# A change to a kernel

A Trainium2 kernel in Tile for eight cores. Each change is traced through the code before it is run; then its result is given, and at the end why.

## The reference

~~~python
import numpy as np
import jax
import jax.numpy as jnp
def _softmax(x, axis=-1):
    return jax.nn.softmax(x, axis=axis)
def _gelu(x):
    return jax.nn.gelu(x, approximate=True)
def _silu(x):
    return jax.nn.silu(x)
def _sigmoid(x):
    return jax.nn.sigmoid(x)
def _layernorm(x, axis=-1, eps=1e-05):
    m = jnp.mean(x, axis=axis, keepdims=True)
    v = jnp.var(x, axis=axis, keepdims=True)
    return (x - m) / jnp.sqrt(v + eps)
def _scatter_add(tgt, idx, src, axis=0):
    return tgt.at[idx].add(src)
def _segment_sum(src, seg, n):
    return jax.ops.segment_sum(src, seg, n)
kernel_name = 'mk_macaron_d1_jaxref_r8_4bf8b1'
def setup_float32(seed: int=0):
    np.random.seed(seed)
    _w = jnp.asarray
    def _L0_attn_setup():
        import jax, jax.numpy as jnp
        import numpy as np
        B, T, D = (4, 256, 256)
        H = 16
        HD = D // H
        key = jax.random.key(0)
        ks = jax.random.split(key, 10)
        s = 0.02
        return {'x': jax.random.normal(ks[0], (B, T, D), dtype=jnp.float32), 'Wq': jax.random.normal(ks[1], (D, D), dtype=jnp.float32) * s, 'bq': jnp.zeros((D,), dtype=jnp.float32), 'Wk': jax.random.normal(ks[2], (D, D), dtype=jnp.float32) * s, 'bk': jnp.zeros((D,), dtype=jnp.float32), 'Wv': jax.random.normal(ks[3], (D, D), dtype=jnp.float32) * s, 'bv': jnp.zeros((D,), dtype=jnp.float32), 'Wo': jax.random.normal(ks[4], (D, D), dtype=jnp.float32) * s, 'bo': jnp.zeros((D,), dtype=jnp.float32)}
    _L0_attn_in = _L0_attn_setup()
    def _L0_ffn_setup():
        import jax, jax.numpy as jnp
        import numpy as np
        GOLDEN_CENTER = 1.0 / np.e
        GOLDEN_LOWER = 0.5 - np.log(4.0 / 3.0)
        GOLDEN_UPPER = 0.5
        def _golden_weights(x, Wr, temperature):
            inh = jax.nn.sigmoid(x @ Wr / temperature)
            in_zone = (inh >= GOLDEN_LOWER) & (inh <= GOLDEN_UPPER)
            distance = jnp.abs(inh - GOLDEN_CENTER)
            weights = jnp.exp(-distance / 0.1) * in_zone.astype(x.dtype)
            wsum = jnp.sum(weights, axis=-1, keepdims=True)
            no_expert = wsum < 1e-08
            fb = jnp.exp(-distance / 0.3)
            _, top2 = jax.lax.top_k(fb, 2)
            fb_mask = jnp.sum(jax.nn.one_hot(top2, weights.shape[-1], dtype=x.dtype), axis=-2)
            fb_w = fb * fb_mask
            fb_w = fb_w / jnp.maximum(jnp.sum(fb_w, axis=-1, keepdims=True), 1e-08)
            weights = jnp.where(no_expert, fb_w, weights)
            weights = weights / jnp.maximum(jnp.sum(weights, axis=-1, keepdims=True), 1e-08)
            return weights
        key = jax.random.key(0)
        ks = jax.random.split(key, 5)
        B, T, D, E, F = (2, 256, 256, 8, 256)
        s_in = 1.0 / np.sqrt(D)
        s_f = 1.0 / np.sqrt(F)
        return {'x': jax.random.normal(ks[0], (B, T, D), dtype=jnp.float32), 'Wg': jax.random.normal(ks[1], (E, D, F), dtype=jnp.float32) * s_in, 'Wu': jax.random.normal(ks[2], (E, D, F), dtype=jnp.float32) * s_in, 'Wd': jax.random.normal(ks[3], (E, F, D), dtype=jnp.float32) * s_f, 'Wr': jax.random.normal(ks[4], (D, E), dtype=jnp.float32) * s_in, 'temperature': jnp.ones((1,), dtype=jnp.float32)}
    _L0_ffn_in = _L0_ffn_setup()
    _d = {'L0_attn_x': _L0_attn_in['x'], 'L0_attn_Wq': _L0_attn_in['Wq'], 'L0_attn_bq': _L0_attn_in['bq'], 'L0_attn_Wk': _L0_attn_in['Wk'], 'L0_attn_bk': _L0_attn_in['bk'], 'L0_attn_Wv': _L0_attn_in['Wv'], 'L0_attn_bv': _L0_attn_in['bv'], 'L0_attn_Wo': _L0_attn_in['Wo'], 'L0_attn_bo': _L0_attn_in['bo'], 'L0_ffn_Wg': _L0_ffn_in['Wg'], 'L0_ffn_Wu': _L0_ffn_in['Wu'], 'L0_ffn_Wd': _L0_ffn_in['Wd'], 'L0_ffn_Wr': _L0_ffn_in['Wr'], 'L0_ffn_temperature': _L0_ffn_in['temperature']}
    _x0 = _d['L0_attn_x']
    _d['L0_attn_x'] = jax.random.normal(jax.random.fold_in(jax.random.key(0), 1), (4, 512, 256), dtype=_x0.dtype)
    del _x0
    return _d
def reference_float32(L0_attn_x, L0_attn_Wq, L0_attn_bq, L0_attn_Wk, L0_attn_bk, L0_attn_Wv, L0_attn_bv, L0_attn_Wo, L0_attn_bo, L0_ffn_Wg, L0_ffn_Wu, L0_ffn_Wd, L0_ffn_Wr, L0_ffn_temperature):
    def _L0_attn_ref(x, Wq, bq, Wk, bk, Wv, bv, Wo, bo):
        import jax, jax.numpy as jnp
        import numpy as np
        B, T, D = (4, 256, 256)
        H = 16
        HD = D // H
        b, t, _ = x.shape
        def split_heads(y):
            return y.reshape(b, t, H, HD).transpose(0, 2, 1, 3)
        q = split_heads(x @ Wq.T + bq)
        k = split_heads(x @ Wk.T + bk)
        v = split_heads(x @ Wv.T + bv)
        scale = 1.0 / jnp.sqrt(jnp.float32(HD))
        scores = jnp.einsum('bhqd,bhkd->bhqk', q, k) * scale
        causal = jnp.triu(jnp.ones((t, t), dtype=bool), k=1)
        scores = jnp.where(causal, -jnp.inf, scores)
        attn = jax.nn.softmax(scores, axis=-1)
        ctx = jnp.einsum('bhqk,bhkd->bhqd', attn, v)
        ctx = ctx.transpose(0, 2, 1, 3).reshape(b, t, D)
        return ctx @ Wo.T + bo
    def _L0_ffn_ref(x, Wg, Wu, Wd, Wr, temperature):
        import jax, jax.numpy as jnp
        import numpy as np
        GOLDEN_CENTER = 1.0 / np.e
        GOLDEN_LOWER = 0.5 - np.log(4.0 / 3.0)
        GOLDEN_UPPER = 0.5
        def _golden_weights(x, Wr, temperature):
            inh = jax.nn.sigmoid(x @ Wr / temperature)
            in_zone = (inh >= GOLDEN_LOWER) & (inh <= GOLDEN_UPPER)
            distance = jnp.abs(inh - GOLDEN_CENTER)
            weights = jnp.exp(-distance / 0.1) * in_zone.astype(x.dtype)
            wsum = jnp.sum(weights, axis=-1, keepdims=True)
            no_expert = wsum < 1e-08
            fb = jnp.exp(-distance / 0.3)
            _, top2 = jax.lax.top_k(fb, 2)
            fb_mask = jnp.sum(jax.nn.one_hot(top2, weights.shape[-1], dtype=x.dtype), axis=-2)
            fb_w = fb * fb_mask
            fb_w = fb_w / jnp.maximum(jnp.sum(fb_w, axis=-1, keepdims=True), 1e-08)
            weights = jnp.where(no_expert, fb_w, weights)
            weights = weights / jnp.maximum(jnp.sum(weights, axis=-1, keepdims=True), 1e-08)
            return weights
        weights = _golden_weights(x, Wr, temperature)
        gate = jnp.einsum('btd,edf->betf', x, Wg)
        up = jnp.einsum('btd,edf->betf', x, Wu)
        h = jax.nn.silu(gate) * up
        e_out = jnp.einsum('betf,efd->betd', h, Wd)
        out = jnp.einsum('bte,betd->btd', weights, e_out)
        return out
    x = L0_attn_x
    x = x + 0.5 * _L0_ffn_ref(_layernorm(x, axis=-1), L0_ffn_Wg, L0_ffn_Wu, L0_ffn_Wd, L0_ffn_Wr, L0_ffn_temperature)
    x = x + _L0_attn_ref(_layernorm(x, axis=-1), L0_attn_Wq, L0_attn_bq, L0_attn_Wk, L0_attn_bk, L0_attn_Wv, L0_attn_bv, L0_attn_Wo, L0_attn_bo)
    x = x + 0.5 * _L0_ffn_ref(_layernorm(x, axis=-1), L0_ffn_Wg, L0_ffn_Wu, L0_ffn_Wd, L0_ffn_Wr, L0_ffn_temperature)
    return x
_drawn_inputs = setup_float32
def setup_float32(seed=0):
    import zlib
    import numpy as np
    out = dict(_drawn_inputs(seed))
    spreads = {'L0_attn_bq': (0.0, 0.8),
     'L0_attn_bk': (0.0, 0.8),
     'L0_attn_bv': (0.0, 0.1),
     'L0_attn_bo': (0.0, 0.1)}
    factors = {'L0_attn_Wq': 8.0, 'L0_attn_Wk': 8.0, 'L0_attn_Wv': 3.303}
    for name, (base, spread) in spreads.items():
        noise = np.random.default_rng([zlib.crc32(name.encode()), seed]).standard_normal(out[name].shape)
        drawn = base * np.exp(spread * noise) if base else spread * noise
        out[name] = jnp.asarray(drawn.astype(out[name].dtype))
    for name, factor in factors.items():
        out[name] = (out[name] * factor).astype(out[name].dtype)
    return out
def setup_inputs():
    return {k: jnp.asarray(v).astype(jnp.bfloat16) for k, v in setup_float32(0).items()}
def reference(**inputs):
    out = reference_float32(**{k: v.astype(jnp.float32) for k, v in inputs.items()})
    return jax.tree.map(lambda v: v.astype(jnp.bfloat16), out)
~~~

## The kernel

This version passes the check below.

~~~python
import numpy as np
import concourse.bass as bass
import concourse.tile as tile
from concourse import mybir
from concourse.libnrt import (
    TRN2_NUM_CORES_PER_NODE,
    PhysicalAddress,
    get_dma_mask_from_physical,
    logical_to_physical_core_id,
)
from concourse.masks import make_identity
BF = mybir.dt.bfloat16
F32 = mybir.dt.float32
ALU = mybir.AluOpType
ACT = mybir.ActivationFunctionType
AX = mybir.AxisListType
POOL = mybir.EngineType.Pool
P = 128
D = 256
E = 8
F = 256
H = 16
HD = 16
LN_EPS = 1e-5
G_CENTER = float(1.0 / np.e)
G_LOWER = float(0.5 - np.log(4.0 / 3.0))
G_UPPER = 0.5
CHIP = list(range(8))
LNEXP = "natural_log_exp_and_others"
SILU = "silu_and_others"
BIG = 1e30
SC = float(1.0 / np.sqrt(HD))
def input_shard_spec():
    return {
        "L0_attn_x": (("core_a", "core_b"), "hbm", None),
        "L0_attn_Wq": ("hbm", None),
        "L0_attn_Wk": ("hbm", None),
        "L0_attn_Wv": ("hbm", None),
        "L0_attn_bq": ("hbm",),
        "L0_attn_bk": ("hbm",),
        "L0_attn_bv": ("hbm",),
    }
def _route(arm, rank):
    lg = arm.logical - arm.logical % 8 + rank
    slot = arm.node_id_4
    dst = logical_to_physical_core_id(lg % TRN2_NUM_CORES_PER_NODE, slot & 1, trn_type="TRN2")
    pa = PhysicalAddress.from_phys(dst)
    mask = get_dma_mask_from_physical(arm.pa.phys, dst)
    return pa, mask
def _phys_tables_equal():
    n = TRN2_NUM_CORES_PER_NODE
    a = [logical_to_physical_core_id(i, 0, trn_type="TRN2") for i in range(n)]
    b = [logical_to_physical_core_id(i, 1, trn_type="TRN2") for i in range(n)]
    return a == b
def _n_engines(mask):
    return bin(mask).count("1")
def kernel(tc: tile.TileContext, ins: dict, outs: list) -> None:
    nc = tc.nc
    n_arms = TRN2_NUM_CORES_PER_NODE if _phys_tables_equal() else 4 * TRN2_NUM_CORES_PER_NODE
    with (
        tc.sbuf_pool(name="const", bufs=1) as cp,
        tc.sbuf_pool(name="work", bufs=2) as wp,
        tc.psum_pool(name="ps", bufs=4) as pp,
    ):
        xall = [cp.tile([P, 2, 2, P], BF, name=f"xall{b}") for b in range(2)]
        xc = [cp.tile([P, 2, P], BF, name=f"xc{b}") for b in range(2)]
        gath = [cp.tile([P, 8, D], BF, name=f"gath{b}") for b in range(2)]
        shared = [t[:] for t in xall + xc + gath]
        with tc.collective(replica_groups=[CHIP], shared_outs=shared, sems=7) as cc:
            with tc.manual_schedule(engines={mybir.EngineType.PE}):
                Kernel(tc, ins, outs[0], n_arms, cp, wp, pp, xall, xc, gath, cc).run()
class Kernel:
    def __init__(self, tc, ins, out, n_arms, cp, wp, pp, xall, xc, gath, cc):
        self.tc, self.nc, self.ins, self.out, self.n_arms = tc, tc.nc, ins, out, n_arms
        self.cp, self.wp, self.pp = cp, wp, pp
        self.xall, self.xc, self.gath, self.cc = xall, xc, gath, cc
        self.n_routers = 0
        self.chain = None
    def s_slot(self, shape, dt=F32):
        return self.pp.tile(shape, dt, name="s", tag="s", bufs=4)
    def t_slot(self, shape, dt=F32):
        return self.pp.tile(shape, dt, name="t", tag="t", bufs=3)
    def c_slot(self, shape, dt=F32):
        return self.pp.tile(shape, dt, name="c", tag="c", bufs=1)
    def mm(self, o, l, r, start, stop=True):
        self.nc.tensor.matmul(o, l, r, start=start, stop=stop, skip_group_check=True)
    def warm(self, n, cols=512):
        if n:
            w = self.t_slot([P, 512])
            for _ in range(n):
                self.mm(w[:, 0:cols], self.ones[:, 0:P], self.ones[:, 0:cols], True)
    def order(self, ins, after):
        if after is not None:
            self.tc.add_manual_dep(
                ins.ins,
                after.ins.name,
                mybir.DependencyInfo(mybir.DependencyClass.NoSync, mybir.DependencyReason.DATA),
                reason="engine order",
            )
    def table(self, name, after=None):
        self.order(self.nc.scalar.preload_act_table_set(name), after)
    def setup(self):
        nc, cp, ins = self.nc, self.cp, self.ins
        xa = self.xa = cp.tile([P, 2, D], BF, name="xa")
        nc.sync.dma_start(out=xa[:], in_=ins["L0_attn_x"][0].rearrange("(n p) d -> p n d", p=P))
        wr = self.wr = cp.tile([P, 2, E], BF, name="wr")
        nc.scalar.dma_start(out=wr[:], in_=ins["L0_ffn_Wr"][:, :].rearrange("(c p) e -> p c e", p=P))
        temp = self.temp = cp.tile([P, 1], BF, name="temp")
        nc.scalar.dma_start(out=temp[:], in_=ins["L0_ffn_temperature"][:].unsqueeze(0).broadcast_to([P, 1]))
        ones = self.ones = cp.tile([P, 512], BF, name="ones")
        nc.vector.memset(ones[:], 1.0)
        eps = self.eps = cp.tile([P, 1], F32, name="eps")
        nc.vector.memset(eps[:], LN_EPS)
        half = self.half = cp.tile([P, 1], F32, name="half")
        nc.vector.memset(half[:], -0.5)
        self.table(LNEXP)
        dbias = self.dbias = cp.tile([P, 1], F32, name="dbias")
        nc.vector.memset(dbias[:], (0.5 - G_CENTER) / 0.6)
        ident = self.ident = cp.tile([P, P], BF, name="ident")
        make_identity(nc, ident[:])
        self.fbvs = [cp.tile([P, nb, 14], F32, name=f"fbv{nb}{i}") for i, nb in enumerate((2, 2))]
        for t in self.fbvs:
            for i in range(6):
                nc.gpsimd.memset(t[:, :, 8 + i : 9 + i], -1.0 - i)
        wg = self.wg = cp.tile([P, E, 2, F], BF, name="wg")
        wu = self.wu = cp.tile([P, E, 2, F], BF, name="wu")
        wd = self.wd = cp.tile([P, E, 2, D], BF, name="wd")
        src = {
            "g": (wg, ins["L0_ffn_Wg"][:, :, :].rearrange("e (c p) f -> p e c f", p=P)),
            "u": (wu, ins["L0_ffn_Wu"][:, :, :].rearrange("e (c p) f -> p e c f", p=P)),
            "d": (wd, ins["L0_ffn_Wd"][:, :, :].rearrange("e (c p) f -> p e c f", p=P)),
        }
        def load(k, p):
            t, a = src[k]
            for e in (2 * p, 2 * p + 1):
                nc.sync.dma_start(out=t[:, e], in_=a[:, e])
        for p in range(2):
            load("g", p)
            load("u", p)
        self.bqk = cp.tile([P, 2, 8, 32], BF, name="bqk")
        nc.gpsimd.memset(self.bqk[:], 0.0)
        nc.gpsimd.memset(self.bqk[0:1, 1, :, HD : HD + 1], 1.0)
        self.bo = cp.tile([P, D], BF, name="bo")
        nc.gpsimd.memset(self.bo[:], 0.0)
        for i, k in enumerate("qk"):
            nc.gpsimd.dma_start(
                out=self.bqk[0:1, i, :, 0:HD], in_=ins[f"L0_attn_b{k}"][:].rearrange("(h d) -> h d", d=HD).unsqueeze(0)
            )
        self.boT = cp.tile([P, 2], BF, name="boT")
        nc.gpsimd.dma_start(out=self.boT[:], in_=ins["L0_attn_bo"][:].rearrange("(c p) -> p c", p=P))
        nc.gpsimd.dma_start(out=self.bo[0:1, :], in_=ins["L0_attn_bo"][:].unsqueeze(0))
        self.bvT = cp.tile([P, 1], BF, name="bvT")
        nc.gpsimd.dma_start(out=self.bvT[:], in_=ins["L0_attn_bv"][:].unsqueeze(1))
        self.wraw = {}
        for p in range(2, 4):
            load("g", p)
            load("u", p)
        for k in "qkv":
            w = cp.tile([P, D], BF, name=f"wraw_{k}")
            nc.sync.dma_start(out=w[:], in_=ins[f"L0_attn_W{k}"][:, :])
            self.wraw[k] = w
        w = self.wraw["o"] = cp.tile([P, 2, D], BF, name="wraw_o")
        nc.sync.dma_start(out=w[:], in_=ins["L0_attn_Wo"][:, :].rearrange("(c p) i -> p c i", p=P))
        for p in range(4):
            load("d", p)
        self.pid_sp = nc.sync.snap(nc.sync.partition_id())
    def setup_late(self):
        nc, cp = self.nc, self.cp
        self.negq = cp.tile([P, 2, P], BF, name="negq")
        self.cap = cp.tile([P, 2, P], BF, name="cap")
        for t, sgn, keep, fill in ((self.negq, 1, 0.0, -BIG), (self.cap, -1, BIG, 0.0)):
            nc.gpsimd.memset(t[:], keep)
            nc.gpsimd.affine_select(
                out=t[:],
                in_=t[:],
                pattern=[[0, 2], [-sgn, P]],
                compare_op=ALU.is_ge,
                fill=fill,
                base=0,
                channel_multiplier=sgn,
            )
        self.va = cp.tile([P, 4, 8, HD + 1], BF, name="va")
        nc.gpsimd.memset(self.va[:, :, :, HD : HD + 1], 1.0)
        self.ex = [cp.tile([P, n, 4, 32], BF, name=f"ex{i}") for i, n in enumerate((1, 1, 2, 2, 2))]
        for t in self.ex:
            nc.gpsimd.memset(t[:], 0.0)
        self.wqk = cp.tile([P, 2, 2, 8, 32], BF, name="wqk")
        nc.gpsimd.memset(self.wqk[:], 0.0)
    def ln_stats(self, src, mv):
        st = self.wp.tile([P, 6], F32, name="st")
        self.nc.vector.bn_stats(st[:], src)
        return lambda: self.nc.vector.bn_aggr(mv, st[:])
    def ln_rstd(self, mv, rs):
        nc = self.nc
        lv = self.wp.tile([P, 1], F32, name="lv")
        nc.scalar.activation(lv[:], mv[:, 1:2], ACT.Ln, bias=self.eps[:], scale=1.0)
        self.last_exp = nc.scalar.activation(rs, lv[:], ACT.Exp, scale=-0.5)
    def ln_rstd_pool(self, mv, rs):
        nc = self.nc
        lv = self.wp.tile([P, 1], F32, name="lv")
        nc.gpsimd.tensor_tensor(lv[:], mv[:, 1:2], self.eps[:], ALU.add)
        nc.gpsimd.tensor_tensor(rs, lv[:], self.half[:], ALU.pow)
    def ln_norm(self, src, mv, rs):
        xn = self.wp.tile([P, D], BF, name="xn")
        self.nc.vector.tensor_scalar(xn[:], src, mv[:, 0:1], rs, ALU.subtract, ALU.mult)
        return xn
    def ln_b(self, xn, xnT):
        self.ln_t(xn, xnT)()
    def ln_t(self, xn, xnT, slot=None, copy=None):
        nc = self.nc
        pt = (slot or self.t_slot)([P, 2 * P], BF)
        for c in range(2):
            nc.tensor.transpose(pt[:, c * P : (c + 1) * P], xn[:, c * P : (c + 1) * P], self.ident[:])
        return lambda: (copy or nc.vector.tensor_copy)(xnT, pt[:])
    def router(self, lgs, mv, rs):
        nc = self.nc
        nb = 2
        k = f"_{self.n_routers}"
        fbv = self.fbvs[self.n_routers]
        self.n_routers += 1
        def tile(shape, name, dt=F32):
            return self.cp.tile(shape, dt, name=name + k)
        t = tile([P, nb, E], "t_lg")
        rsi = tile([P, nb], "rsi")
        for b in range(nb):
            nc.vector.scalar_tensor_tensor(t[:, b, :], self.sneg[:], mv[:, b, 0:1], lgs[b](), ALU.mult, ALU.add)
            yield
        nc.vector.tensor_scalar(rsi[:], rs[:], self.invt[:], None, ALU.mult)
        yield
        th = tile([P, nb, E], "th")
        for b in range(nb):
            nc.scalar.activation(th[:, b, :], t[:, b, :], ACT.Tanh, scale=rsi[:, b : b + 1])
        dist = tile([P, nb, E], "dist")
        nc.scalar.activation(dist[:], th[:], ACT.Abs, bias=self.dbias[:], scale=0.5 / 0.6)
        nc.scalar.activation(dist[:], dist[:], ACT.Tanh)
        yield
        zone = tile([P, nb, E], "zone")
        nc.vector.tensor_scalar(zone[:], th[:], 2.0 * G_LOWER - 1.0, None, ALU.is_ge)
        nc.vector.scalar_tensor_tensor(zone[:], th[:], 2.0 * G_UPPER - 1.0, zone[:], ALU.is_le, ALU.mult)
        fb = fbv[:, :, 0:8]
        ex = tile([P, nb, E], "ex")
        nc.vector.tensor_scalar(ex[:], dist[:], 1.0, None, ALU.add)
        nc.vector.reciprocal(ex[:], ex[:])
        nc.vector.tensor_scalar(fb, ex[:], 2.0, -1.0, ALU.mult, ALU.add)
        yield
        rep = tile([P, nb, 8], "rep")
        hit = tile([P, nb, 14], "hit")
        nc.vector.tensor_tensor(ex[:], fb, fb, ALU.mult)
        for b in range(nb):
            nc.vector.max(rep[:, b, :], fb[:, b, :])
        nc.vector.tensor_tensor(ex[:], ex[:], fb, ALU.mult)
        two = tile([P, nb], "two")
        nc.vector.tensor_tensor(two[:], rep[:, :, 0], rep[:, :, 1], ALU.add)
        nc.vector.tensor_copy(rep[:, :, 2:8], fbv[:, :, 8:14])
        wz = tile([P, nb, E], "wz")
        ws = tile([P, nb], "ws")
        nc.vector.tensor_tensor(wz[:], ex[:], zone[:], ALU.mult)
        for b in range(nb):
            nc.vector.match_replace(hit[:, b, :], rep[:, b, :], fbv[:, b, :], -9.0)
        nc.vector.tensor_reduce(ws[:], wz[:], AX.X, ALU.add)
        sel = tile([P, nb, E], "sel")
        nc.vector.scalar_tensor_tensor(sel[:], hit[:, :, 0:8], -8.0, fb, ALU.is_lt, ALU.mult)
        none = tile([P, nb], "none")
        nc.vector.tensor_scalar(none[:], ws[:], 1e-8, None, ALU.is_lt)
        nc.vector.scalar_tensor_tensor(two[:], ws[:], 1e-8, two[:], ALU.is_lt, ALU.mult)
        for b in range(nb):
            nc.vector.scalar_tensor_tensor(
                wz[:, b, :], sel[:, b, :], none[:, b : b + 1], wz[:, b, :], ALU.mult, ALU.add
            )
        nc.vector.tensor_tensor(ws[:], ws[:], two[:], ALU.add)
        nc.vector.tensor_scalar(ws[:], ws[:], 1e-8, 2.0, ALU.max, ALU.mult)
        nc.vector.reciprocal(ws[:], ws[:])
        wt = tile([P, nb, E], "wt", BF)
        self.chain = nc.vector.tensor_tensor(wt[:], wz[:], ws[:].unsqueeze(2).broadcast_to([P, nb, E]), ALU.mult)
        yield wt
    def spread(self, wt, wb, b, i):
        nc = self.nc
        for g in range(2):
            pw = self.s_slot([P, 4, P])
            for e in range(4):
                nc.tensor.matmul(
                    pw[:, e, :],
                    wt[:, i, 4 * g + e : 4 * g + e + 1].broadcast_to([P, P]),
                    self.ident[:],
                    start=True,
                    stop=True,
                )
            nc.scalar.copy(wb[:, b, 4 * g : 4 * g + 4, :], pw[:])
    def gate_up(self, p, b, xnT, spare=False):
        self.gate_up_mm(p, b, xnT, spare)()
    def gate_up_mm(self, p, b, xnT, spare=False, mid=None):
        nc = self.nc
        g = self.s_slot([P, 2, 2, P])
        u = (self.c_slot if spare else self.t_slot)([P, 2, 2, P])
        for ps, w in ((g, self.wg), (u, self.wu)):
            if ps is u and mid:
                mid()
            for e in range(2):
                for fc in range(2):
                    for c in range(2):
                        self.mm(
                            ps[:, e, fc, :], w[:, 2 * p + e, c, fc * P : (fc + 1) * P], xnT[:, c, :], c == 0, c == 1
                        )
        def rest():
            sg = self.wp.tile([P, 2, 2, P], BF, name="sg", bufs=3)
            self.last_silu = nc.scalar.activation(sg[:], g[:], ACT.Silu)
            h = self.wp.tile([P, 2, 2, P], BF, name="h", bufs=8)
            self.order(nc.vector.tensor_tensor(h[:], u[:], sg[:], ALU.mult), self.chain)
            self.hs[p, b] = h
        return rest
    def weigh(self, p, b, wb, eng):
        hw = self.wp.tile([P, 2, 2, P], BF, name="hw", bufs=8)
        eng.tensor_tensor(
            hw[:],
            self.hs[p, b][:],
            wb[:, b, 2 * p : 2 * p + 2, :].unsqueeze(2).broadcast_to([P, 2, 2, P]),
            ALU.mult,
        )
        self.hs[p, b] = hw
    def down(self, p, b, y, first, last):
        hw = self.hs[p, b]
        for e in range(2):
            for fc in range(2):
                self.mm(
                    y[:],
                    hw[:, e, fc, :],
                    self.wd[:, 2 * p + e, fc, :],
                    first and e == 0 and fc == 0,
                    last and e == 1 and fc == 1,
                )
    def downs(self, b, res=None):
        y = self.c_slot([P, D]) if b == 0 else self.s_slot([P, D])
        if res is not None:
            self.mm(y[:], self.ident[:], res, True, False)
        for p in range(4):
            self.down(p, b, y, res is None and p == 0, p == 3)
        return y
    def weighs(self, b, wb):
        for p in range(4):
            self.weigh(p, b, wb, self.nc.gpsimd if p == 2 else self.nc.vector)
    def attn_weights(self):
        nc, cp = self.nc, self.cp
        self.wv = cp.tile([P, 2, P], BF, name="wv")
        pb = self.s_slot([P, 4])
        for i in range(2):
            for ch in range(2):
                w = self.bqk[:, i, 4 * ch : 4 * ch + 4, :].rearrange("p h r -> p (h r)")
                self.mm(pb[:, 2 * i + ch : 2 * i + ch + 1], w, self.ones[:, 0:1], i == 0 and ch == 0)
        self.bT = cp.tile([P, 4], F32, name="bT")
        nc.vector.tensor_copy(self.bT[:], pb[:])
        self.bvf = cp.tile([P, 1], F32, name="bvf")
        nc.vector.tensor_copy(self.bvf[:], self.bvT[:])
        pt = self.s_slot([P, 3, 2, P], BF)
        for i, k in enumerate("qkv"):
            for c in range(2):
                nc.tensor.transpose(pt[:, i, c, :], self.wraw[k][:, c * P : (c + 1) * P], self.ident[:])
        def copies():
            for i in range(2):
                nc.scalar.copy(self.wqk[:, i, :, :, 0:HD], pt[:, i].rearrange("p c (h d) -> p c h d", d=HD))
            nc.scalar.copy(self.wv[:], pt[:, 2])
        return copies
    def out_weights(self):
        nc, cp = self.nc, self.cp
        self.wo = cp.tile([P, 2, D], BF, name="wo")
        self.wor = cp.tile([P, 2, 2, E], BF, name="wor")
        pt = self.s_slot([P, 2, 2, P], BF)
        pw = self.s_slot([P, 2, E])
        for c in range(2):
            for oc in range(2):
                nc.tensor.transpose(pt[:, c, oc, :], self.wraw["o"][:, oc, c * P : (c + 1) * P], self.ident[:])
        for c in range(2):
            for oc in range(2):
                self.mm(pw[:, c, :], self.wraw["o"][:, oc, c * P : (c + 1) * P], self.wr[:, oc, :], c == 0 and oc == 0)
        nc.scalar.copy(self.wo[:], pt[:].rearrange("p c o t -> p c (o t)"))
        nc.vector.tensor_copy(self.wor[:, 0], pw[:])
        nc.vector.tensor_tensor(self.wor[:, 1], pw[:], self.wor[:, 0], ALU.subtract)
    def qkv(self, b):
        nc = self.nc
        x = self.xall[b]
        ps = [self.s_slot([P, 2, 2, P]) for _ in range(2)]
        for i in (1, 0):
            for ch in range(2):
                for c in range(2):
                    w = self.wqk[:, i, c, 4 * ch : 4 * ch + 4, :].rearrange("p h r -> p (h r)")
                    self.mm(ps[i][:, ch], w, x[:, :, c, :], c == 0, c == 1)
        for ch in range(2):
            nc.vector.tensor_scalar(self.kT[:, ch, b:4:2, :], ps[1][:, ch], self.bT[:, 2 + ch : 3 + ch], None, ALU.add)
            nc.scalar.activation(
                self.qT[:, ch, b:4:2, :], ps[0][:, ch], ACT.Identity, bias=self.bT[:, ch : ch + 1], scale=1.0
            )
        v = self.s_slot([P, 2, P])
        for n in range(2):
            for c in range(2):
                self.mm(v[:, n, :], x[:, n, c, :], self.wv[:, c, :], n == 0 and c == 0, c == 1)
        nc.scalar.copy(self.va[:, b:4:2, :, 0:HD], v[:].rearrange("p n (h d) -> p n h d", d=HD))
    GROUPS = (("x", 0), ("x", 1), ("y", 0), ("y", 1), ("z", None))
    def parts(self, g):
        kind, ch = self.GROUPS[g]
        if kind == "x":
            return [(ch, 3, 0, 4)]
        if kind == "y":
            return [(ch, 2, 0, 3), (ch, 0, 3, 1)]
        return [(0, 1, 0, 2), (1, 1, 2, 2)]
    def diagonal(self, g, tile):
        kind = self.GROUPS[g][0]
        return tile[:, 3:4, :] if kind == "x" else tile[:, 2:4, :] if kind == "y" else tile[:, 1:4:2, :]
    def scores(self, g, half):
        nc = self.nc
        tiles = []
        for j in (2 * half, 2 * half + 1):
            t = self.s_slot([P, 4, P])
            if j % 2 < 1:
                self.fill(t)
            d = self.diagonal(g, t)
            self.mm(d, self.ident[:], self.negq[:, 0 : d.shape[1], :], True)
            tiles.append((j, t))
        todo = []
        for i in range(len(self.parts(g))):
            for j, t in tiles:
                ch, qb, col, nk = self.parts(g)[i]
                r = slice(32 * j, 32 * j + 32)
                todo.append((t[:, col : col + nk, :], self.qT[r, ch, qb, :], self.kT[r, ch, 0:nk, :], False))
        def maxima():
            for j, t in tiles:
                ps = self.parts(g)
                if self.GROUPS[g][0] == "z":
                    nc.vector.tensor_reduce(
                        self.ex[g][:, :, j, HD],
                        t[:].rearrange("p (a k) t -> p a (k t)", a=2),
                        AX.X,
                        ALU.max,
                        negate=True,
                    )
                else:
                    for i, (ch, qb, col, nk) in enumerate(ps):
                        nc.vector.tensor_reduce(
                            self.ex[g][:, i, j, HD : HD + 1],
                            t[:, col : col + nk, :].rearrange("p k t -> p (k t)"),
                            AX.X,
                            ALU.max,
                            negate=True,
                        )
        return todo, maxima
    def shift(self, g):
        nc = self.nc
        ps = self.parts(g)
        t = (self.s_slot if g == 4 else self.t_slot)([P, len(ps), P])
        for i, (ch, qb, _, _) in enumerate(ps):
            self.mm(t[:, i, :], self.ident[:], self.qT[:, ch, qb, :], i == 0)
        for i in range(len(ps)):
            self.mm(t[:, i, :], self.ex[g][:, i].rearrange("p j k -> p (j k)"), self.ident[:], False)
        q = self.cp.tile([P, len(ps), P], BF, name=f"qs{g}")
        (nc.vector.tensor_copy if g == 4 else nc.scalar.copy)(q[:], t[:])
        self.qs[g] = q
    def fill(self, t):
        self.mm(t[:].rearrange("p k t -> p (k t)"), self.ones[:, 0:P], self.ones[:], True)
    def probs(self, g, half, last, spare):
        nc = self.nc
        tiles = [(2 * half, self.t_slot([P, 4, P]))]
        tiles.append((2 * half + 1, (self.s_slot if spare else self.t_slot)([P, 4, P])))
        for _ in range(last if not spare else min(last, 1)):
            self.fill(tiles[0][1])
        todo = []
        for i, (ch, qb, col, nk) in enumerate(self.parts(g)):
            for kb in range(nk):
                for j, t in tiles:
                    r = slice(32 * j, 32 * j + 32)
                    todo.append((t[:, col + kb, :], self.kT[r, ch, kb, :], self.qs[g][r, i, :], i == 0 and kb == 0))
        def exps():
            pts = []
            for j, t in tiles:
                pT = self.wp.tile([P, 4, P], BF, name="pT", bufs=8)
                self.last_exp = nc.scalar.activation(pT[:], t[:], ACT.Exp, scale=SC)
                d = self.diagonal(g, pT)
                if last:
                    nc.vector.tensor_tensor(d, d, self.cap[:, 0 : d.shape[1], :], ALU.min)
                else:
                    nc.gpsimd.affine_select(
                        out=d,
                        in_=d,
                        pattern=[[0, d.shape[1]], [1, P]],
                        compare_op=ALU.is_ge,
                        fill=0.0,
                        base=0,
                        channel_multiplier=-1,
                    )
                pts.append((j, pT))
            def pv():
                for j, pT in pts:
                    for i, (ch, qb, col, nk) in enumerate(self.parts(g)):
                        h = 4 * ch + j
                        kind = self.GROUPS[g][0]
                        for kb in range(nk):
                            key = (kind, i if kind == "y" else 0)
                            if kind not in self.ctx:
                                slot = self.s_slot if kind == "y" else self.c_slot
                                self.ctx[kind] = slot([P, 2 if kind == "y" else 1, 8, HD + 1])
                                start = True
                            else:
                                start = False
                            self.mm(
                                self.ctx[kind][:, key[1], h, :], pT[:, col + kb, :], self.va[:, kb, h, :], start
                            )
            return pv
        return todo, exps
    def normalise(self, kind):
        nc = self.nc
        ctx = self.ctx[kind]
        n = 2 if kind == "y" else 1
        rz = self.cp.tile([P, n, 8], F32, name=f"rz{kind}")
        nc.vector.reciprocal(rz[:], ctx[:, :, :, HD])
        cx = self.cp.tile([P, n, 8, HD], BF, name=f"cx{kind}")
        nc.vector.tensor_tensor(
            cx[:], ctx[:, :, :, 0:HD], rz[:].unsqueeze(3).broadcast_to([P, n, 8, HD]), ALU.mult
        )
        return cx
    def ctx_T(self, cx, i, pt, n):
        self.nc.tensor.transpose(pt[:, n, :], cx[:, i].rearrange("p h d -> p (h d)"), self.ident[:])
    def issue(self, *lists):
        for k in range(max([len(x) for x in lists], default=0)):
            for x in lists:
                for o, l, r, start in x[2 * k : 2 * k + 2]:
                    self.mm(o, l, r, start)
    def swap(self, dst, src, sem):
        cc = self.cc
        for arm in self.tc.SwitchCoreId([POOL], n=self.n_arms):
            p = arm.logical % 2
            pa, mask = _route(arm, (arm.logical % 8) ^ 1)
            cc.remote_dma(dst(p), src(p), remote_sem=sem, pid=pa.pnc, routing_id=pa.rid, dma_engine_mask=mask)
            cc.wait_inc(sem, _n_engines(mask), acquire=[dst(1 - p)])
    def gather(self, b, sems):
        nc, cc, g = self.nc, self.cc, self.gath[b]
        n = P // len(sems)
        for arm in self.tc.SwitchCoreId([POOL], n=self.n_arms):
            rank = arm.logical % 8
            if rank:
                pa, mask = _route(arm, 0)
                for i, sem in enumerate(sems):
                    q = slice(i * n, i * n + n)
                    cc.remote_dma(
                        g[q, rank], g[q, 0], remote_sem=sem, pid=pa.pnc, routing_id=pa.rid, dma_engine_mask=mask
                    )
            else:
                total = 0
                for r in range(1, 8):
                    dst = logical_to_physical_core_id(
                        (arm.logical + r) % TRN2_NUM_CORES_PER_NODE, arm.node_id_4 & 1, trn_type="TRN2"
                    )
                    total += _n_engines(get_dma_mask_from_physical(dst, arm.pa.phys))
                for i, sem in enumerate(sems):
                    cc.wait_inc(sem, total, acquire=[g[i * n : i * n + n, 1:8]])
        o = self.out[:, :, :].rearrange("b (h n p) d -> p (b h) n d", p=P, h=2)
        with self.tc.If(self.pid_sp == 0):
            for i in range(len(sems)):
                q = slice(i * n, i * n + n)
                nc.sync.dma_start(out=o[q, :, b, :], in_=g[q])
    def run(self):
        nc, cp, wp = self.nc, self.cp, self.wp
        self.setup()
        sem = self.cc.sems
        xa, ident = self.xa, self.ident
        xaT = cp.tile([P, 2, 2, P], BF, name="xaT")
        mv1 = cp.tile([P, 2, 2], F32, name="mv1")
        rs1 = cp.tile([P, 2], F32, name="rs1")
        xnT1 = [cp.tile([P, 2, P], BF, name=f"xnT1{b}") for b in range(2)]
        flat = lambda t: t[:].rearrange("p c t -> p (c t)")
        front = self.tc.manual_schedule(engines={mybir.EngineType.DVE, mybir.EngineType.Activation})
        with front:
            par = nc.vector.snap(nc.vector.partition_id() % 2)
            self.own = {n: nc.vector.snap(par * n) for n in (P, D)}
            self.oth = {n: nc.vector.snap((1 - par) * n) for n in (P, D)}
            self.warm(4)
            pt = self.s_slot([P, 2, 2, P], BF)
            for n in range(2):
                for c in range(2):
                    nc.tensor.transpose(pt[:, n, c, :], xa[:, n, c * P : (c + 1) * P], ident[:])
            self.warm(1)
            self.warm(1)
            sp = self.c_slot([P, E])
            for c in range(2):
                self.mm(sp[:], self.ones[:, 0:P], self.wr[:, c, :], c == 0, c == 1)
            for b in range(2):
                self.ln_stats(xa[:, b, :], mv1[:, b])()
                self.ln_rstd(mv1[:, b], rs1[:, b : b + 1])
            self.table(SILU)
            xn = [self.ln_norm(xa[:, 0, :], mv1[:, 0], rs1[:, 0:1])]
            nc.vector.tensor_copy(xaT[:], pt[:])
            invt = self.invt = cp.tile([P, 1], F32, name="invt")
            nc.vector.tensor_scalar(invt[:], self.temp[:], 2.0, None, ALU.mult)
            sneg = self.sneg = cp.tile([P, E], F32, name="sneg")
            nc.vector.tensor_scalar(sneg[:], sp[:], -1.0, None, ALU.mult)
            nc.vector.reciprocal(invt[:], invt[:])
            self.ln_b(xn[0], flat(xnT1[0]))
            lgp = self.s_slot([P, 2, E])
            for n in range(2):
                for c in range(2):
                    self.mm(lgp[:, n, :], xaT[:, n, c, :], self.wr[:, c, :], n == 0 and c == 0)
            self.warm(1, 256)
            xn.append(self.ln_norm(xa[:, 1, :], mv1[:, 1], rs1[:, 1:2]))
            r = self.router([lambda: lgp[:, 0, :], lambda: lgp[:, 1, :]], mv1, rs1)
            for _ in range(3):
                next(r)
            rest = self.gate_up_mm(0, 0, xnT1[0], mid=lambda: self.ln_b(xn[1], flat(xnT1[1])))
            next(r)
            next(r)
            self.hs = {}
            rest()
            self.gate_up(0, 1, xnT1[1])
            wt1 = next(r)
        self.setup_late()
        wb1 = cp.tile([P, 2, E, P], BF, name="wb1")
        x1 = cp.tile([P, 2, D], F32, name="x1")
        mv2 = cp.tile([P, 2, 2], F32, name="mv2")
        rs2 = cp.tile([P, 2], F32, name="rs2")
        self.qT = cp.tile([P, 2, 4, P], BF, name="qT")
        self.kT = cp.tile([P, 2, 4, P], BF, name="kT")
        xn = [None, None]
        pool, dve = nc.gpsimd, nc.vector
        def finish(b):
            y = self.downs(b, xa[:, b, :])
            with self.tc.high_priority():
                self.ln_stats(y[:], mv2[:, b])()
                nc.scalar.copy(x1[:, b, :], y[:])
                self.ln_rstd(mv2[:, b], rs2[:, b : b + 1])
                xn[b] = self.ln_norm(x1[:, b, :], mv2[:, b], rs2[:, b : b + 1])
        self.gate_up(1, 0, xnT1[0])
        self.gate_up(1, 1, xnT1[1], spare=True)
        self.gate_up(2, 0, xnT1[0])
        self.gate_up(2, 1, xnT1[1])
        self.spread(wt1, wb1, 0, 0)
        self.weigh(0, 0, wb1, dve)
        self.weigh(1, 0, wb1, dve)
        self.weigh(2, 0, wb1, dve)
        self.gate_up(3, 0, xnT1[0])
        self.spread(wt1, wb1, 1, 1)
        self.weigh(0, 1, wb1, pool)
        self.weigh(1, 1, wb1, pool)
        self.weigh(2, 1, wb1, pool)
        self.attn_weights()()
        self.weigh(3, 0, wb1, dve)
        self.gate_up(3, 1, xnT1[1])
        self.out_weights()
        self.table(LNEXP, self.last_silu)
        self.weigh(3, 1, wb1, dve)
        finish(0)
        finish(1)
        for b in range(2):
            if b:
                self.warm(3)
            self.ln_b(xn[b], self.xall[b][:].rearrange("p h c t -> p (h c t)")[:, bass.ds(self.own[D], D)])
            x = self.xall[b]
            self.swap(lambda p: x[:, p], lambda p: x[:, p], sem[b])
        self.qkv(0)
        self.qkv(1)
        xlT = [cp.tile([P, 2, 2, P], BF, name=f"xlT{b}") for b in range(2)]
        hl = [cp.tile([P, 2, D], BF, name=f"hl{b}") for b in range(2)]
        for b in range(2):
            nc.gpsimd.tensor_copy(hl[b][:, 0, :], x1[:, b, :])
            nc.gpsimd.tensor_tensor(hl[b][:, 1, :], x1[:, b, :], hl[b][:, 0, :], ALU.subtract)
        def halves(b):
            pt = self.t_slot([P, 2, 2, P], BF)
            for i in range(2):
                for c in range(2):
                    nc.tensor.transpose(pt[:, i, c, :], hl[b][:, i, c * P : (c + 1) * P], ident[:])
            nc.scalar.copy(xlT[b][:], pt[:])
        self.qs, self.ctx = {}, {}
        LEAD = 4
        s_steps = [(g, h) for g in range(5) for h in (0, 1)]
        t_steps = [(g, h) for g in range(5) for h in (1, 0)]
        xs = {}
        x2 = cp.tile([P, 2, D], F32, name="x2")
        mv3 = cp.tile([P, 2, 2], F32, name="mv3")
        rs3 = cp.tile([P, 2], F32, name="rs3")
        xnT3 = [cp.tile([P, 2, P], BF, name=f"xnT3{b}") for b in range(2)]
        give = [cp.tile([P, P], BF, name=f"give{b}") for b in range(2)]
        wb3 = cp.tile([P, 2, E, P], BF, name="wb3")
        lg3 = []
        def trade(b, both):
            nc.vector.tensor_scalar(give[b][:], both[:, bass.ds(self.oth[P], P)], self.bvf[:], None, ALU.add)
            nc.vector.tensor_scalar(
                self.xc[b][:].rearrange("p c t -> p (c t)")[:, bass.ds(self.own[P], P)],
                both[:, bass.ds(self.own[P], P)],
                self.bvf[:],
                None,
                ALU.add,
            )
            self.swap(lambda p: self.xc[b][:, p], lambda p: give[b][:], sem[2 + b])
        def out_pre(b):
            po = self.s_slot([P, D])
            self.mm(po[:], self.ones[:, 0:P], self.bo[:], True, False)
            for i in range(2):
                self.mm(po[:], ident[:], hl[b][:, i, :], False, False)
            return po
        def out_proj(b, po):
            for c in range(2):
                self.mm(po[:], self.xc[b][:, c], self.wo[:, c], False, c == 1)
        def logits(b):
            if b == 0:
                lg3.append(self.c_slot([P, 2, E]))
            lg = lg3[0][:, b, :]
            for c in range(2):
                self.mm(lg, self.boT[:, c : c + 1].broadcast_to([P, P]), self.wr[:, c, :], b == 0 and c == 0, False)
                for i in range(2):
                    self.mm(lg, xlT[b][:, i, c, :], self.wr[:, c, :], False, False)
            for c in range(2):
                for i in range(2):
                    self.mm(lg, self.xc[b][:, c], self.wor[:, i, c], False, c == 1 and i == 1)
        pv = {}
        LAG = 2
        for i in range(-LEAD, 10):
            a = self.scores(*s_steps[i + LEAD]) if i + LEAD < 10 else None
            if -3 <= i < -1:
                halves(i + 3)
            if i % 2 and -1 <= i < 7:
                self.shift((i + 1) // 2)
            t = self.probs(*t_steps[i], 2 * (i >= 6), 6 <= i < 8) if i >= 0 else None
            self.issue(*([a[0]] if a else []), *([t[0]] if t else []))
            if a:
                a[1]()
            if i == 7:
                self.shift(4)
            if t:
                pv[i] = t[1]()
            for k in range(10):
                if k in pv and k <= (i - LAG if i < 8 else i - 1):
                    pv.pop(k)()
                    if k == 3:
                        xs["x"] = self.normalise("x")
                    if k == 7:
                        xs["y"] = self.normalise("y")
        ptb = self.s_slot([P, 2, P], BF)
        self.ctx_T(xs["x"], 0, ptb, 1)
        pty = self.s_slot([P, 2, P], BF)
        self.ctx_T(xs["y"], 1, pty, 0)
        self.ctx_T(xs["y"], 0, pty, 1)
        trade(0, pty[:].rearrange("p n t -> p (n t)"))
        pv.pop(9)()
        po = [out_pre(0)]
        xs["z"] = self.normalise("z")
        self.ctx_T(xs["z"], 0, ptb, 0)
        self.warm(1)
        trade(1, ptb[:].rearrange("p n t -> p (n t)"))
        with self.tc.manual_schedule(engines={mybir.EngineType.DVE, mybir.EngineType.Activation}):
            r = self.router([lambda: lg3[0][:, 0, :], lambda: lg3[0][:, 1, :]], mv3, rs3)
            out_proj(0, po[0])
            self.ln_stats(po[0][:], mv3[:, 0])()
            nc.scalar.copy(x2[:, 0, :], po[0][:])
            self.ln_rstd(mv3[:, 0], rs3[:, 0:1])
            self.table(SILU)
            logits(0)
            next(r)
            xn = [self.ln_norm(x2[:, 0, :], mv3[:, 0], rs3[:, 0:1])]
            po.append(out_pre(1))
            self.warm(1)
            out_proj(1, po[1])
            self.warm(1)
            self.ln_stats(po[1][:], mv3[:, 1])()
            nc.scalar.copy(x2[:, 1, :], po[1][:])
            self.ln_rstd_pool(mv3[:, 1], rs3[:, 1:2])
            self.ln_b(xn[0], flat(xnT3[0]))
            logits(1)
            rest = self.gate_up_mm(0, 0, xnT3[0])
            next(r)
            next(r)
            xn.append(self.ln_norm(x2[:, 1, :], mv3[:, 1], rs3[:, 1:2]))
            next(r)
            rest1 = self.gate_up_mm(1, 0, xnT3[0])
            copy = self.ln_t(xn[1], flat(xnT3[1]), self.c_slot, nc.scalar.copy)
            next(r)
            self.chain = None
            rest()
            rest1()
            copy()
            wt = next(r)
        for p in range(2, 4):
            self.gate_up(p, 0, xnT3[0], spare=p == 3)
        self.gate_up(0, 1, xnT3[1])
        self.gate_up(1, 1, xnT3[1])
        self.spread(wt, wb3, 0, 0)
        self.weighs(0, wb3)
        self.gate_up(2, 1, xnT3[1])
        self.spread(wt, wb3, 1, 1)
        self.gate_up(3, 1, xnT3[1])
        self.weighs(1, wb3)
        y = self.downs(0)
        nc.vector.tensor_tensor(self.gath[0][:, 0, :], y[:], x2[:, 0, :], ALU.add)
        self.gather(0, sem[4:5])
        y = self.downs(1)
        nc.vector.tensor_tensor(self.gath[1][:, 0, :], y[:], x2[:, 1, :], ALU.add)
        self.gather(1, sem[5:7])
~~~

## The check

Each version is built for the chip and then run in the instruction-level simulator with its race detector on. The run must end, and the outputs must be finite and agree with the reference within bounds. A version can fail by a data race, a semaphore race, a deadlock, NaN or inf, wrong values, a read of memory that it has not written, or a refusal by the build. The simulator fills memory that was never written with NaN and refuses most reads of bytes that still belong to an earlier tile. Tile gives a tile its slot at its first write; tiles of one tag take their slots in the order in which the code first writes them, while other ready work may be reordered; a deadlock over slots is found when the kernel is built.

## Change 1, to the kernel above

~~~diff
--- before.py
+++ after.py
@@ -118,6 +118,8 @@
         nc.vector.memset(dbias[:], (0.5 - G_CENTER) / 0.6)
         ident = self.ident = cp.tile([P, P], BF, name="ident")
         make_identity(nc, ident[:])
+        self.wts = [cp.tile([P, 2, 2, 64], BF, name=f"wts{i}") for i in range(2)]
+        self.row = cp.tile([P, 4, P], BF, name="row")
         self.fbvs = [cp.tile([P, nb, 14], F32, name=f"fbv{nb}{i}") for i, nb in enumerate((2, 2))]
         for t in self.fbvs:
             for i in range(6):
@@ -184,6 +186,13 @@
         self.ex = [cp.tile([P, n, 4, 32], BF, name=f"ex{i}") for i, n in enumerate((1, 1, 2, 2, 2))]
         for t in self.ex:
             nc.gpsimd.memset(t[:], 0.0)
+        for t in self.wts:
+            nc.gpsimd.memset(t[:], 0.0)
+        for j in range(2):
+            q = slice(64 * j, 64 * j + 64)
+            nc.gpsimd.tensor_copy(
+                self.row[q], self.ident[q, 64 * j : 64 * j + 4].unsqueeze(2).broadcast_to([64, 4, P])
+            )
         self.wqk = cp.tile([P, 2, 2, 8, 32], BF, name="wqk")
         nc.gpsimd.memset(self.wqk[:], 0.0)
     def ln_stats(self, src, mv):
@@ -270,22 +279,28 @@
         nc.vector.tensor_tensor(ws[:], ws[:], two[:], ALU.add)
         nc.vector.tensor_scalar(ws[:], ws[:], 1e-8, 2.0, ALU.max, ALU.mult)
         nc.vector.reciprocal(ws[:], ws[:])
-        wt = tile([P, nb, E], "wt", BF)
-        self.chain = nc.vector.tensor_tensor(wt[:], wz[:], ws[:].unsqueeze(2).broadcast_to([P, nb, E]), ALU.mult)
+        wt = self.wts[self.n_routers - 1]
+        for b in range(nb):
+            self.chain = nc.vector.tensor_scalar(
+                wt[:, b, :, 0:4], wz[:, b, :].rearrange("p (j r) -> p j r", j=2), ws[:, b : b + 1], None, ALU.mult
+            )
         yield wt
-    def spread(self, wt, wb, b, i):
-        nc = self.nc
-        for g in range(2):
-            pw = self.s_slot([P, 4, P])
-            for e in range(4):
-                nc.tensor.matmul(
-                    pw[:, e, :],
-                    wt[:, i, 4 * g + e : 4 * g + e + 1].broadcast_to([P, P]),
-                    self.ident[:],
-                    start=True,
-                    stop=True,
-                )
-            nc.scalar.copy(wb[:, b, 4 * g : 4 * g + 4, :], pw[:])
+    def flip(self, wt, b):
+        nc = self.nc
+        pt = self.s_slot([P, P], BF)
+        nc.tensor.transpose(pt[:], wt[:, b].rearrange("p j k -> p (j k)"), self.ident[:])
+        wT = self.wp.tile([P, P], BF, name="wT")
+        nc.scalar.copy(wT[:], pt[:])
+        return wT
+    def spread(self, wT, wb, b):
+        nc = self.nc
+        pw = [self.s_slot([P, 4, P]) for _ in range(2)]
+        for r in range(4):
+            for j in range(2):
+                q = slice(64 * j, 64 * j + 64)
+                self.mm(pw[j][:, r, :], self.row[q, r, :], wT[q, :], r == 0)
+        for j in range(2):
+            nc.scalar.copy(wb[:, b, 4 * j : 4 * j + 4, :], pw[j][:])
     def gate_up(self, p, b, xnT, spare=False):
         self.gate_up_mm(p, b, xnT, spare)()
     def gate_up_mm(self, p, b, xnT, spare=False, mid=None):
@@ -627,12 +642,13 @@
         self.gate_up(1, 1, xnT1[1], spare=True)
         self.gate_up(2, 0, xnT1[0])
         self.gate_up(2, 1, xnT1[1])
-        self.spread(wt1, wb1, 0, 0)
+        wT = [self.flip(wt1, b) for b in range(2)]
+        self.spread(wT[0], wb1, 0)
         self.weigh(0, 0, wb1, dve)
         self.weigh(1, 0, wb1, dve)
         self.weigh(2, 0, wb1, dve)
         self.gate_up(3, 0, xnT1[0])
-        self.spread(wt1, wb1, 1, 1)
+        self.spread(wT[1], wb1, 1)
         self.weigh(0, 1, wb1, pool)
         self.weigh(1, 1, wb1, pool)
         self.weigh(2, 1, wb1, pool)
@@ -776,10 +792,11 @@
             self.gate_up(p, 0, xnT3[0], spare=p == 3)
         self.gate_up(0, 1, xnT3[1])
         self.gate_up(1, 1, xnT3[1])
-        self.spread(wt, wb3, 0, 0)
+        wT = [self.flip(wt, b) for b in range(2)]
+        self.gate_up(2, 1, xnT3[1])
+        self.spread(wT[0], wb3, 0)
         self.weighs(0, wb3)
-        self.gate_up(2, 1, xnT3[1])
-        self.spread(wt, wb3, 1, 1)
+        self.spread(wT[1], wb3, 1)
         self.gate_up(3, 1, xnT3[1])
         self.weighs(1, wb3)
         y = self.downs(0)
~~~

### Trace

**Step 1. Hunks in order.**
- `setup`: two tiles `wts[i]` [P,2,2,64] BF and `row` [P,4,P] BF, in the bufs=1 pool `cp`. Nothing is written here.
- `setup_late`: GpSimd memsets both `wts` to 0.0, and two GpSimd copies fill `row` from `ident`.
- `router`: the last product becomes two DVE `tensor_scalar` ops into `wts[n_routers - 1][:, b, :, 0:4]`. The fresh `wt` tile goes away.
- `flip` is new: a transpose into an "s" slot, then a ScalarE copy into `wT` (pool `wp`, bufs 2).
- `spread`: two "s" slots and eight matmuls of K = 64, then two copies to `wb`.
- `run`, first FFN: two flips, then `spread(wT[b], wb1, b)`.
- `run`, second FFN: two flips, `gate_up(2, 1)` moved ahead of the first spread.

**Step 2. Space.** Per partition, `wts` adds 2 × 512 = 1024 bytes, `row` 1024 and `wT` 2 × 256. The three FFN weight tiles take 8 KiB each. Growth is small, so no full sum is needed.

**Step 3. Contents of `row`.** For j = 0, partitions 0..63 copy `ident[0:64, 0:4]` broadcast over 128 columns, so row[p, r, m] = 1 only where p = r. For j = 1, partitions 64..127 copy `ident[64:128, 64:68]`, giving 1 where p = 64 + r. Source and destination are both [64,4,128] and both in SBUF, which GpSimd can reach. `make_identity(nc, ident[:])` in `setup` writes the source earlier. Every byte of `row` is covered by the two halves.

**Step 4. The spread algebra.** `flip` flattens (j, k) to 128 columns, so wT[64j + k, n] = wt[n, b, j, k]. The matmul gives out[m, n] = sum over p of row[p, r, m] · wT[p, n] = wt[n, b, j, r]. The router puts expert 4j + r there through `wz[:, b, :].rearrange("p (j r) -> p j r", j=2)`. The copy to `wb[:, b, 4 * j : 4 * j + 4, :]` lands expert 4j + r at the right index. For j = 1, r = 3 that is expert 7. The layout is right, provided columns 4..63 of each 64-block hold finite values, because 0 × NaN would spoil the sum. That is what the memset is for.

**Step 5. Bits and banks in `spread`.** Do the K = 64 matmuls at partitions 0 and 64 share a bank? They use different row tiles, and the Trainium skill's PSUM page warns that two row tiles writing one bank × quadrant at once collide. Here j = 0 writes `pw[0]` and j = 1 writes `pw[1]`, each [P,4,P] fp32 = 2048 bytes, one full bank apiece. Within one bank all four matmuls share one row tile. `r == 0` starts and clears that bank's bits; r = 1, 2, 3 fall on columns with clear bits and overwrite. There is no collision and no stale sum.

**Step 6. Slots of tag "s".** There are four. The first FFN issues g(2,1), flip 0, flip 1, pw[0], pw[1], then g(3,0). Flip 0's slot is freed by a ScalarE copy that depends only on its transpose. Before pw[0] is written, wT[0] must exist, which needs that same copy. By pw[1] the outstanding slots are at most g(2,1), flip 0, flip 1 and pw[0], all freed by Silu or copy instructions that depend on no later PE work. No cycle appears. `wT` is allocated twice per FFN with bufs 2; the second FFN's copies wait for the first FFN's spread reads, issued long before.

**Step 7. Second FFN order.** Moving `gate_up(2, 1)` ahead of the first `weighs` leaves live `h` tiles (0..3, 0), (0,1), (1,1), (2,1), seven out of bufs=8. The eighth comes from `gate_up(3, 1)`, after `weighs(0, wb3)`. It fits.

**Step 8. Operand legality of the router product.** The output [P,2,4] has step 64 between j blocks; the input is a [P,2,4] view of fp32; the scalar `ws[:, b : b + 1]` is [P,1] fp32. All three start at partition 0 in SBUF. `self.chain` ends as the b = 1 instruction, which follows b = 0 on DVE. The generator has six yields (2 + 1 + 1 + 1 + 1), and the first FFN calls 3 + 2 + 1 = 6 nexts, so `wt1` is the tile from the last yield. Index: `n_routers` becomes 1 in the first router, hence `wts[0]`; the second router sets 2, hence `wts[1]`.

**Step 9. When is `wts` cleared?** The question is whether the memset precedes the router's write. The memset is in `setup_late`, not `setup`. In `run` the sequence is `with front:` … `wt1 = next(r)` as the last line of that block, then `self.setup_late()`. So in the code's order:
1. DVE writes `wts[0][:, 0, :, 0:4]` and `wts[0][:, 1, :, 0:4]`, the first FFN's weights.
2. GpSimd runs `for t in self.wts: nc.gpsimd.memset(t[:], 0.0)`, whose first trip covers all 256 elements per partition of `wts[0]`, columns 0:4 included.
3. PE transposes `wt[:, b]` in `flip`.

Could the memset be moved ahead, being on another engine? The bytes overlap, and Tile tracks write-after-write dependences, so the memset waits for both DVE writes. The transpose then waits for the memset. The weights are gone on every schedule: `wts[0]` is all zeros at flip time.

**Step 10. Following the zeros.** wT[0] and wT[1] are zero, so each matmul in `spread` yields 0 and `wb1` is 0 for all eight experts. Each `weigh` multiplies `hs` by 0, and `hs` is finite. In `finish(b)`, `downs(b, xa[:, b, :])` adds the residual through the identity, then sums zeros: y = x. The term 0.5 · FFN of the first layer is dropped. No divisor uses `wts`; normalisation happens in `ws` beforehand. Variance of x stays near 1, so no NaN arises.

**Step 11. Size of the error.** Gate and up have a spread near 1, expert outputs a few tenths, and the weights sum to 0.5 after the factor 2.0 in `ws`. The missing term is of order 0.1 to 0.3 against x of order 1, on every token, and it also alters the attention input. That is far above bfloat16 rounding.

**Step 12. The second router.** `wts[1]` is memset in `setup_late`, long before the second router writes columns 0:4, so the tail columns are zero and the weights survive. This FFN is right apart from its altered input.

**Step 13. Weighing.** Races are excluded by tracked dependences, slots do not cycle, operands are legal, and no unwritten byte is read, since the memset covers the tail. The one certain fault is the late clear of `wts[0]`, which erases the first FFN's routing weights. The run should end with finite outputs that miss one half-FFN term, so the comparison should be what fails.

Verdict before the run: it gives wrong values (chance of passing: 3 in 100).

### Result

The version gave wrong values.

~~~text
AssertionError: relative error 2.428398e-01 > 2e-2
assert 0.2428397689336091 < 0.02
~~~

## Why change 1 failed

Another version passed the same check. Against the failing version (the hunks that bear on the fault; 4 others are left out):

~~~diff
--- before.py
+++ after.py
@@ -166,6 +166,13 @@
         for p in range(4):
             load("d", p)
         self.pid_sp = nc.sync.snap(nc.sync.partition_id())
+        for t in self.wts:
+            nc.gpsimd.memset(t[:], 0.0)
+        for j in range(2):
+            q = slice(64 * j, 64 * j + 64)
+            nc.gpsimd.tensor_copy(
+                self.row[q], self.ident[q, 64 * j : 64 * j + 4].unsqueeze(2).broadcast_to([64, 4, P])
+            )
     def setup_late(self):
         nc, cp = self.nc, self.cp
         self.negq = cp.tile([P, 2, P], BF, name="negq")
@@ -186,13 +193,6 @@
         self.ex = [cp.tile([P, n, 4, 32], BF, name=f"ex{i}") for i, n in enumerate((1, 1, 2, 2, 2))]
         for t in self.ex:
             nc.gpsimd.memset(t[:], 0.0)
-        for t in self.wts:
-            nc.gpsimd.memset(t[:], 0.0)
-        for j in range(2):
-            q = slice(64 * j, 64 * j + 64)
-            nc.gpsimd.tensor_copy(
-                self.row[q], self.ident[q, 64 * j : 64 * j + 4].unsqueeze(2).broadcast_to([64, 4, P])
-            )
         self.wqk = cp.tile([P, 2, 2, 8, 32], BF, name="wqk")
         nc.gpsimd.memset(self.wqk[:], 0.0)
     def ln_stats(self, src, mv):
~~~

The fault is a clear issued after the data. `front` ends with `wt1 = next(r)`. By then the router has written `wt[:, b, :, 0:4]` of `wts[0]` through its two `tensor_scalar` instructions, one per b. The next statement is `self.setup_late()`, whose `for t in self.wts: nc.gpsimd.memset(t[:], 0.0)` covers all 2 × 2 × 64 = 256 elements per partition, the written columns included.

Tile orders overlapping accesses as the code writes them. The memset therefore waits for the router, and `flip` waits for the memset. `wT` is zero, `wb1` is zero, and every `weigh` by `wb1` gives zero. In `finish`, `self.downs(b, xa[:, b, :])` leaves only x, so the first half-FFN term is missing. The message reports 2.428398e-01 against 2e-2. That this missing term makes up the whole figure is likely, since the message names no buffer. `wts[1]` is cleared before the second router writes it and survives.

The repair moves the memsets into `setup`, ahead of the router, and drops them from `setup_late`. That cures the cause. The deciding rule, program order of overlapping writes, comes from the code and the language's dependency tracking. A chip would execute the same ordered clear and give wrong output too (not run). The original kernel had no such clear: each router allocated a fresh `wt` tile.

The trace in hindsight. Step 9 decided it, by setting `wt1 = next(r)` against the following `self.setup_late()`. Step 10 carried the zeros to y = x.

One step was false in a detail. Step 6 says that every slot outstanding at `pw[1]` is freed by an instruction that depends on no later PE work. The copy out of `pw[0]` waits for its r = 3 matmul, which PE issues after the first write of `pw[1]`. The conclusion stands, because `pw[1]` needs only one of the slots of g(2,1) and the two flips, and those are freed without later PE work. The recounts hold: 2 × 512 = 1024 bytes for `wts`, 256 elements per memset, six yields against 3 + 2 + 1 nexts, and seven live `h` tiles of 8.

Step 11 estimated the missing term at 0.1 to 0.3 against x of order 1; the reported 0.2428, a relative error of the final output, is of the same order. Step 3 rested on the unprinted body of `make_identity`. The run reached a comparison with a finite error, which settles the doubts about slots, operand legality and unwritten reads for this version in the simulator. No second fault was named.

To carry over. When a per-call tile becomes a persistent buffer that is cleared once, place the clear in the run's program order against the first real write. A late-setup function called after that write makes dependency tracking enforce the loss, with no race to report.
